# A change to a kernel

A Trainium2 kernel in Tile. Each change is traced through the code before it is run; then its result is given, and at the end why.

## The inputs

The reference program's inputs, by name, type and shape:

~~~text
L0_attn_x: float32 [16, 256, 128]
L0_attn_Wq: float32 [128, 128]
L0_attn_bq: float32 [128]
L0_attn_Wk: float32 [128, 32]
L0_attn_bk: float32 [32]
L0_attn_Wv: float32 [128, 32]
L0_attn_bv: float32 [32]
L0_attn_Wo: float32 [128, 128]
L0_attn_bo: float32 [128]
L0_ffn_gate_w: float32 [8, 128]
L0_ffn_experts_gate_up: float32 [8, 352, 128]
L0_ffn_experts_down: float32 [8, 128, 176]
L0_ffn_shared_gate_w: float32 [352, 128]
L0_ffn_shared_up_w: float32 [352, 128]
L0_ffn_shared_down_w: float32 [128, 352]
L0_ffn_shared_expert_gate_w: float32 [1, 128]
L1_attn_W_DQ: float32 [128, 32]
L1_attn_b_DQ: float32 [32]
L1_attn_W_UQ: float32 [32, 1024]
L1_attn_b_UQ: float32 [1024]
L1_attn_W_DKV: float32 [128, 32]
L1_attn_b_DKV: float32 [32]
L1_attn_W_UK: float32 [32, 1024]
L1_attn_b_UK: float32 [1024]
L1_attn_W_UV: float32 [32, 1024]
L1_attn_b_UV: float32 [1024]
L1_attn_W_QR: float32 [32, 256]
L1_attn_b_QR: float32 [256]
L1_attn_W_KR: float32 [128, 32]
L1_attn_b_KR: float32 [32]
L1_attn_W_O: float32 [1024, 128]
L1_attn_b_O: float32 [128]
L1_ffn_W1: float32 [128, 32]
L1_ffn_b1: float32 [32]
L1_ffn_W2: float32 [32, 8]
L1_ffn_b2: float32 [8]
L1_ffn_Wa: float32 [8, 128, 512]
L1_ffn_Wb: float32 [8, 512, 128]
~~~

## The kernel

This version passes the check below.

~~~python
import math
from contextlib import ExitStack
import concourse.bass as bass
import concourse.tile as tile
from concourse import mybir
from concourse.bass import ds, ts
from concourse.masks import make_identity
from concourse._compat import with_exitstack
F32 = mybir.dt.float32
I32 = mybir.dt.int32
AF = mybir.ActivationFunctionType
ALU = mybir.AluOpType
AX = mybir.AxisListType
PSUM = bass.MemoryType.PSUM
P = 128
D = 128
SEQ = 256
TB = 512
NB = TB // SEQ
NTT = TB // P
NST = SEQ // P
EPS = 1e-5
E0, I0, SI0, K0 = 8, 176, 352, 2
R0 = E0 * I0 + SI0
NK0 = (R0 + P - 1) // P
H0, G0, J0, HD0 = 16, 4, 4, 8
SCALE0 = HD0 ** 0.5
H1, DK1, DR1, DC1 = 8, 128, 32, 32
NQ1 = DC1 + DR1
SCALE1 = 1.0 / math.sqrt(DK1 + DR1)
Z1, FF1, RH1, K1 = 8, 512, 32, 3
NF1 = FF1 // P
@with_exitstack
def macaron_kernel(ctx: ExitStack, tc: tile.TileContext, a: dict, out: bass.AP):
    nc = tc.nc
    x = a["x"]
    NT = x.shape[0]
    NBLK = NT // TB
    cpool = ctx.enter_context(tc.tile_pool(name="const", bufs=1))
    small = ctx.enter_context(tc.tile_pool(name="small", bufs=3))
    pre = ctx.enter_context(tc.tile_pool(name="pre", bufs=2))
    wpool = ctx.enter_context(tc.tile_pool(name="zonew", bufs=9))
    psa = ctx.enter_context(tc.tile_pool(name="psa", bufs=2, space=PSUM))
    psb = ctx.enter_context(tc.tile_pool(name="psb", bufs=4, space=PSUM))
    def pa(shape):
        return psa.tile(shape, F32, tag="pa", name="pa")
    def pb(shape):
        return psb.tile(shape, F32, tag="pb", name="pb")
    xs = []
    for t in range(NBLK):
        xt = cpool.tile([P, NTT, D], F32, tag=f"x{t}", name=f"x{t}")
        nc.sync.dma_start(xt, x[ts(t, TB), :].rearrange("(i p) f -> p i f", p=P))
        xs.append(xt)
    def load(name, shape=None, start=0):
        src = a[name]
        t = cpool.tile(list(shape or src.shape), F32, tag=name, name=name)
        nc.gpsimd.dma_start(t[start : start + src.shape[0]], src)
        return t
    def load_rows(name):
        src = a[name]
        t = cpool.tile([P, src.shape[0]], F32, tag=name, name=name)
        nc.gpsimd.dma_start(t, src.partition_broadcast(P))
        return t
    ident = cpool.tile([P, P], F32, tag="ident", name="ident")
    make_identity(nc, ident)
    below = cpool.tile([P, E0, E0], F32, tag="below", name="below")
    nc.vector.memset(below, 0.0)
    for i in range(1, E0):
        nc.vector.memset(below[:, i, 0:i], 1.0)
    w_rt = load("w_rt")
    w_gu = cpool.tile([P, 2 * R0], F32, tag="w_gu", name="w_gu")
    for p in range(E0 // 2 + 1):
        cols = slice(p * 4 * I0, (p + 1) * 4 * I0)
        nc.gpsimd.dma_start(w_gu[:, cols], a["w_gu"][:, cols])
    w_dn = load("w_dn")
    w_q0, w_k0, w_v0, w_o0 = load("w_q0"), load("w_k0"), load("w_v0"), load("w_o0")
    b_q0, b_k0 = load("b_q0"), load("b_k0")
    b_v0, b_o0 = load_rows("b_v0"), load_rows("b_o0")
    w_r1, b_r1, w_r2, b_r2 = load("w_r1"), load("b_r1"), load("w_r2"), load_rows("b_r2")
    iota8 = cpool.tile([P, K1, Z1], F32, tag="iota8", name="iota8")
    ranks = cpool.tile([P, K1, Z1], F32, tag="ranks", name="ranks")
    for e in range(Z1):
        nc.vector.memset(iota8[:, :, e], float(e))
    for k in range(K1):
        nc.vector.memset(ranks[:, k, :], float(k))
    w_dq, b_dq = load("w_dq"), load("b_dq")
    w_dk, b_dk, b_dv = load("w_dk"), load("b_dk"), load_rows("b_dv")
    mq = cpool.tile([P, 2, NQ1 + 2], F32, tag="mq", name="mq")
    nc.vector.memset(mq[:, :, NQ1 + 1 : NQ1 + 2], 0.0)
    nc.gpsimd.dma_start(mq[:, :, DC1 : 2 * DC1], a["w_qr"])
    b_mq = cpool.tile([NQ1 + 2, H1], F32, tag="b_mq", name="b_mq")
    nc.vector.memset(b_mq[NQ1 : NQ1 + 2], 0.0)
    nc.gpsimd.dma_start(b_mq[DC1 : 2 * DC1], a["b_qr"])
    w_vo = cpool.tile([P, 2, D], F32, tag="w_vo", name="w_vo")
    b_vo = cpool.tile([P, D], F32, tag="b_vo", name="b_vo")
    ones = cpool.tile([P, DC1], F32, tag="ones", name="ones")
    nc.gpsimd.memset(ones, 1.0)
    def mla_weights(once):
        def load1(name):
            t = once.tile(list(a[name].shape), F32, tag=name, name=name)
            nc.gpsimd.dma_start(t, a[name])
            return t
        w_uq, w_uk, w_uv = load1("w_uq"), load1("w_uk"), load1("w_uv")
        b_uv, w_o1 = load1("b_uv"), load1("w_o1")
        b_o1 = once.tile([P, D], F32, tag="b_o1", name="b_o1")
        nc.gpsimd.dma_start(b_o1, a["b_o1"].partition_broadcast(P))
        b_uvx = once.tile([P, H1, P], F32, tag="b_uvx", name="b_uvx")
        pm = pb([P, 2, DC1 + 1])
        for h in range(H1):
            nc.tensor.matmul(
                pm[ts(h % 4, DC1), h // 4, :],
                w_uq[:, h, 0:DC1],
                w_uk[:, h, :],
                start=True,
                stop=True,
            )
        nc.vector.tensor_copy(mq[:, :, 0:DC1], pm[:, :, 0:DC1])
        nc.vector.tensor_copy(mq[:, :, NQ1 : NQ1 + 1], pm[:, :, DC1 : DC1 + 1])
        pm = pb([DC1 + 1, H1])
        for h in range(H1):
            nc.tensor.matmul(
                pm[:, h : h + 1],
                w_uk[:, h, :],
                w_uq[:, h, DC1 : DC1 + 1],
                start=True,
                stop=True,
            )
        nc.vector.tensor_copy(b_mq[0:DC1], pm[0:DC1])
        nc.vector.tensor_copy(b_mq[NQ1 : NQ1 + 1], pm[DC1 : DC1 + 1])
        pw = pb([P, 2, D])
        for h in range(H1):
            c, e = divmod(h, 2)
            nc.tensor.matmul(
                pw[ts(c, DC1), e, :], w_uv[:, h, :], w_o1[:, h, :], start=True, stop=True
            )
        nc.vector.tensor_copy(w_vo, pw)
        nc.vector.tensor_copy(b_uvx, b_uv.unsqueeze(2).to_broadcast([P, H1, P]))
        pv = pb([P, D])
        for h in range(H1):
            nc.tensor.matmul(
                pv, b_uvx[:, h, :], w_o1[:, h, :], start=(h == 0), stop=(h == H1 - 1)
            )
        nc.vector.tensor_tensor(b_vo, pv, b_o1, ALU.add)
    def transpose4(src, dst):
        pt = pb([P, NTT, P])
        for i in range(NTT):
            nc.tensor.transpose(pt[:, i, :], src[:, i, :], ident)
        nc.vector.tensor_copy(dst, pt.rearrange("p i f -> p (i f)"))
    def layernorm(t):
        xt = xs[t]
        st = small.tile([P, NTT, 6], F32, name="ln_st")
        mv = small.tile([P, NTT, 2], F32, name="ln_mv")
        for i in range(NTT):
            nc.vector.bn_stats(st[:, i, :], xt[:, i, :])
            nc.vector.bn_aggr(mv[:, i, :], st[:, i, :])
        var = small.tile([P, NTT], F32, name="ln_var")
        nc.vector.tensor_scalar(var, mv[:, :, 1], EPS, None, ALU.add)
        sd = small.tile([P, NTT], F32, name="ln_sd")
        nc.scalar.activation(sd, var, AF.Sqrt)
        y = small.tile([P, NTT], F32, name="ln_y")
        nc.vector.reciprocal(y, sd)
        z = small.tile([P, NTT], F32, name="ln_z")
        nc.vector.tensor_tensor(z, y, y, ALU.mult)
        nc.vector.tensor_tensor(z, z, var, ALU.mult)
        nc.vector.tensor_scalar(z, z, -0.5, 1.5, ALU.mult, ALU.add)
        nc.vector.tensor_tensor(y, y, z, ALU.mult)
        xn = pre.tile([P, NTT, D], F32, name="xn")
        for i in range(NTT):
            nc.vector.tensor_scalar(
                xn[:, i, :], xt[:, i, :], mv[:, i, 0:1], y[:, i : i + 1], ALU.subtract, ALU.mult
            )
        xnT = pre.tile([P, TB], F32, name="xnT")
        transpose4(xn, xnT)
        return xnT
    def softmax(dst, logits, n):
        shape = [P, n, E0]
        m = small.tile([P, n], F32, name="sm_m")
        nc.vector.tensor_reduce(m, logits, AX.X, ALU.max)
        ex = small.tile(shape, F32, name="sm_e")
        nc.vector.tensor_tensor(ex, logits, m.unsqueeze(2).to_broadcast(shape), ALU.subtract)
        nc.scalar.activation(ex, ex, AF.Exp)
        s = small.tile([P, n], F32, name="sm_s")
        nc.vector.tensor_reduce(s, ex, AX.X, ALU.add)
        nc.vector.reciprocal(s, s)
        nc.vector.tensor_tensor(dst, ex, s.unsqueeze(2).to_broadcast(shape), ALU.mult)
    def rank_of(s, n):
        shape = [P, n, E0, E0]
        s_j = s.unsqueeze(2).to_broadcast(shape)
        s_i = s.unsqueeze(3).to_broadcast(shape)
        eq = small.tile(shape, F32, name="kt_eq")
        nc.vector.tensor_tensor(eq, s_j, s_i, ALU.is_equal)
        nc.vector.tensor_tensor(eq, eq, below.unsqueeze(1).to_broadcast(shape), ALU.mult)
        gt = small.tile(shape, F32, name="kt_gt")
        nc.vector.tensor_tensor(gt, s_j, s_i, ALU.is_gt)
        nc.vector.tensor_tensor(gt, gt, eq, ALU.add)
        rank = small.tile([P, n, E0], F32, name="kt_rank")
        nc.vector.tensor_reduce(rank, gt, AX.X, ALU.add)
        return rank
    def keep_top(dst, s, n, k):
        rank = rank_of(s, n)
        nc.vector.tensor_scalar(rank, rank, float(k), None, ALU.is_lt)
        nc.vector.tensor_tensor(dst, rank, s, ALU.mult)
    def add_half(t, yT):
        py = pb([P, NTT, D])
        for i in range(NTT):
            nc.tensor.transpose(py[:, i, :], yT[:, ts(i, P)], ident)
        nc.vector.scalar_tensor_tensor(
            xs[t].rearrange("p i f -> p (i f)"),
            py.rearrange("p i f -> p (i f)"),
            0.5,
            xs[t].rearrange("p i f -> p (i f)"),
            ALU.mult,
            ALU.add,
        )
    def tick(seqs, phases, n):
        for phase, lag in phases:
            if 0 <= n - lag < len(seqs):
                phase(seqs[n - lag])
    def moe_pre(t):
        xnT = layernorm(t)
        lg = pb([P, NTT, E0 + 1])
        for i in range(NTT):
            nc.tensor.matmul(lg[:, i, :], xnT[:, ts(i, P)], w_rt, start=True, stop=True)
        sc = small.tile([P, NTT, E0], F32, name="moe_sc")
        softmax(sc, lg[:, :, 0:E0], NTT)
        w = small.tile([P, NTT, E0], F32, name="moe_w")
        keep_top(w, sc, NTT, K0)
        ws = small.tile([P, NTT], F32, name="moe_ws")
        nc.vector.tensor_copy(ws, lg[:, :, E0])
        nc.scalar.activation(ws, ws, AF.Exp, scale=-1.0)
        nc.vector.tensor_scalar(ws, ws, 1.0, None, ALU.add)
        nc.vector.reciprocal(ws, ws)
        return xnT, w, ws
    def moe(pool, t, xnT, w, ws):
        hT = pool.tile([P, NK0, TB], F32, name="hT", bufs=2)
        def up(i):
            h = pool.tile([P, R0], F32, name="h", bufs=2)
            lhsT = xnT[:, ts(i, P)]
            for p in range(E0 // 2 + 1):
                ps = pa([P, 2, TB])
                for c in range(2):
                    nc.tensor.matmul(
                        ps[:, c, 0 : 2 * I0],
                        lhsT,
                        w_gu[:, ts(2 * p + c, 2 * I0)],
                        start=True,
                        stop=True,
                    )
                sg = pool.tile([P, 2, I0], F32, name="sg", bufs=3)
                if p < E0 // 2:
                    nc.scalar.activation(sg, ps[:, :, 0:I0], AF.Silu)
                    for c in range(2):
                        e = 2 * p + c
                        nc.vector.scalar_tensor_tensor(
                            h[:, ts(e, I0)],
                            sg[:, c, :],
                            w[:, i, e : e + 1],
                            ps[:, c, I0 : 2 * I0],
                            ALU.mult,
                            ALU.mult,
                        )
                else:
                    sgf = sg.rearrange("p c f -> p (c f)")
                    nc.scalar.activation(sgf, ps[:, 0, 0:SI0], AF.Silu)
                    nc.vector.scalar_tensor_tensor(
                        h[:, E0 * I0 : R0],
                        sgf,
                        ws[:, i : i + 1],
                        ps[:, 1, 0:SI0],
                        ALU.mult,
                        ALU.mult,
                    )
            return h
        def turn(i, h):
            for k0 in range(0, NK0, 4):
                ks = range(k0, min(k0 + 4, NK0))
                pt = pb([P, 4, P])
                for k in ks:
                    n = min(P, R0 - k * P)
                    nc.tensor.transpose(pt[0:n, k - k0, :], h[:, k * P : k * P + n], ident)
                whole = [k for k in ks if (k + 1) * P <= R0]
                dst = hT[:, k0 : k0 + len(whole), ts(i, P)]
                copy = nc.vector.tensor_copy if (k0 // 4) % 2 == 0 else nc.scalar.copy
                copy(dst, pt[:, 0 : len(whole), :])
                for k in ks:
                    if k not in whole:
                        n = R0 - k * P
                        copy(hT[0:n, k, ts(i, P)], pt[0:n, k - k0, :])
        last = None
        for i in range(NTT):
            h = up(i)
            if last is not None:
                turn(*last)
            last = (i, h)
        turn(*last)
        py = pb([P, TB])
        for k in range(NK0):
            n = min(P, R0 - k * P)
            nc.tensor.matmul(
                py, w_dn[0:n, k, :], hT[0:n, k, :], start=(k == 0), stop=(k == NK0 - 1)
            )
        yT = pool.tile([P, TB], F32, name="yT", bufs=2)
        nc.scalar.copy(yT, py)
        add_half(t, yT)
    def gqa_pre(t):
        return (layernorm(t),)
    def gqa(pool, t, xnT):
        xt = xs[t]
        nc.gpsimd.tensor_tensor(
            xt, xt, b_o0.unsqueeze(1).to_broadcast([P, NTT, D]), ALU.add
        )
        qT = pool.tile([P, TB], F32, name="qT", bufs=2)
        pq = pb([P, TB])
        nc.tensor.matmul(pq, w_q0, xnT, start=True, stop=True)
        nc.vector.tensor_scalar(qT, pq, b_q0, 1.0 / SCALE0, ALU.add, ALU.mult)
        kT = pool.tile([P, J0, TB], F32, name="kT", bufs=2)
        for j0 in range(0, J0, 2):
            pk = pa([P, 2, TB])
            for j in range(2):
                nc.tensor.matmul(pk[:, j, :], w_k0[:, j0 + j, :], xnT, start=True, stop=True)
            for j in range(2):
                nc.scalar.activation(
                    kT[:, j0 + j, :], pk[:, j, :], AF.Identity, bias=b_k0[:, j0 + j : j0 + j + 1]
                )
        v = pool.tile([P, NTT, TB], F32, name="v", bufs=2)
        for i in range(NTT):
            pv = pb([P, TB])
            nc.tensor.matmul(pv, xnT[:, ts(i, P)], w_v0, start=True, stop=True)
            nc.vector.tensor_tensor(v[:, i, :], pv, b_v0, ALU.add)
        def weights(b, g, sums):
            rows = slice(32 * g, 32 * g + 32)
            pr = []
            for st in range(NST):
                sc = pa([P, J0, SEQ])
                for j0 in range(0, J0, 2):
                    nc.tensor.matmul(
                        sc[:, j0 : j0 + 2, :],
                        qT[rows, ts(b * NST + st, P)],
                        kT[rows, j0 : j0 + 2, ts(b, SEQ)],
                        start=True,
                        stop=True,
                    )
                nm = small.tile([P, J0], F32, name="nm0", bufs=4)
                nc.vector.tensor_reduce(nm, sc, AX.X, ALU.max, negate=True)
                p = pool.tile([P, J0, SEQ], F32, name="p", bufs=4)
                for j in range(J0):
                    h = g * J0 + j
                    nc.scalar.activation(
                        p[:, j, :],
                        sc[:, j, :],
                        AF.Exp,
                        bias=nm[:, j : j + 1],
                        accum_out=sums[:, st, h : h + 1],
                    )
                pr.append(p)
            return pr
        def values(b, g, pr, po):
            rows = slice(32 * g, 32 * g + 32)
            pT = pool.tile([P, J0 * NST, SEQ], F32, name="pT", bufs=2)
            for st in range(NST):
                for half in range(2):
                    pt = pb([P, 2, NST, P])
                    for j in range(2):
                        for s in range(NST):
                            nc.tensor.transpose(
                                pt[:, j, s, :], pr[st][:, 2 * half + j, ts(s, P)], ident
                            )
                    dst = pT[:, ts(half, 4), ts(st, P)]
                    src = pt.rearrange("p j s q -> p (j s) q")
                    if half == 0:
                        nc.vector.tensor_copy(dst, src)
                    else:
                        nc.scalar.copy(dst, src)
            for n in range(J0 * NST):
                j, s = divmod(n, NST)
                nc.tensor.matmul(
                    po[rows, :],
                    v[:, b * NST + s, g * P + j * 32 : g * P + j * 32 + 32],
                    pT[:, n, :],
                    start=(n == 0),
                    stop=(n == J0 * NST - 1),
                )
        def finish(b, sums, po):
            rs = small.tile([P, NST, H0], F32, name="rs0")
            nc.vector.reciprocal(rs, sums)
            rx = small.tile([P, NST, H0, HD0], F32, name="rx0")
            nc.vector.tensor_copy(rx, rs.unsqueeze(3).to_broadcast([P, NST, H0, HD0]))
            pr = pb([P, NST, P])
            for st in range(NST):
                nc.tensor.transpose(
                    pr[:, st, :], rx[:, st].rearrange("p h d -> p (h d)"), ident
                )
            rT = pool.tile([P, SEQ], F32, name="rT", bufs=2)
            nc.scalar.copy(rT, pr.rearrange("p s q -> p (s q)"))
            oT = pool.tile([P, SEQ], F32, name="oT", bufs=2)
            nc.vector.tensor_tensor(oT, po, rT, ALU.mult)
            py = pb([P, NST, D])
            for st in range(NST):
                nc.tensor.matmul(py[:, st, :], oT[:, ts(st, P)], w_o0, start=True, stop=True)
            dst = xt[:, ts(b, NST), :]
            nc.vector.tensor_tensor(dst, dst, py, ALU.add)
        for b in range(NB):
            sums = small.tile([P, NST, H0], F32, name="sums0")
            po = pb([P, SEQ])
            last = None
            for g in range(G0):
                pr = weights(b, g, sums)
                if last is not None:
                    values(b, *last, po)
                last = (g, pr)
            values(b, *last, po)
            finish(b, sums, po)
    def zones_pre(t):
        xnT = layernorm(t)
        pooled = small.tile([P, NB], F32, name="pooled")
        nc.vector.tensor_reduce(
            pooled, xnT.rearrange("p (b s) -> p b s", b=NB), AX.X, ALU.add
        )
        ph = pb([RH1, NB])
        nc.tensor.matmul(ph, w_r1, pooled, start=True, stop=True)
        hr = small.tile([RH1, NB], F32, name="hr")
        nc.scalar.activation(hr, ph, AF.Tanh, bias=b_r1, scale=1.0 / SEQ)
        hx = small.tile([RH1, NB, P], F32, name="hx")
        nc.vector.tensor_copy(hx, hr.unsqueeze(2).to_broadcast([RH1, NB, P]))
        pl = pb([P, NB, Z1])
        for b in range(NB):
            nc.tensor.matmul(pl[:, b, :], hx[:, b, :], w_r2, start=True, stop=True)
        lg = small.tile([P, NB, Z1], F32, name="zone_lg")
        nc.vector.tensor_tensor(
            lg, pl, b_r2.unsqueeze(1).to_broadcast([P, NB, Z1]), ALU.add
        )
        sc = small.tile([P, NB, Z1], F32, name="zone_sc")
        softmax(sc, lg, NB)
        rank = rank_of(sc, NB)
        w = small.tile([P, NB, K1], F32, name="zone_w")
        zi = small.tile([P, NB, K1], F32, name="zone_zi")
        shape = [P, K1, Z1]
        for b in range(NB):
            eq = small.tile(shape, F32, name="zone_eq")
            nc.vector.tensor_tensor(
                eq, rank[:, b, :].unsqueeze(1).to_broadcast(shape), ranks, ALU.is_equal
            )
            pick = small.tile(shape, F32, name="zone_pick")
            nc.vector.tensor_tensor(pick, eq, iota8, ALU.mult)
            nc.vector.tensor_reduce(zi[:, b, :], pick, AX.X, ALU.add)
            nc.vector.tensor_tensor(
                pick, eq, sc[:, b, :].unsqueeze(1).to_broadcast(shape), ALU.mult
            )
            nc.vector.tensor_reduce(w[:, b, :], pick, AX.X, ALU.add)
        number = small.tile([P, NB, K1], I32, name="zone_no")
        nc.vector.tensor_copy(number, zi)
        mats = []
        for b in range(NB):
            for k in range(K1):
                e = nc.sync.value_load(number[0:1, b, k : k + 1], min_val=0, max_val=Z1 - 1)
                m = wpool.tile([P, 2, FF1], F32, name="zone_m")
                nc.sync.dma_start(m, a["w_z"][ds(e, 1)].rearrange("o p c f -> p (o c) f"))
                mats.append(m)
        tot = small.tile([P, NB], F32, name="zone_tot")
        nc.vector.tensor_reduce(tot, w, AX.X, ALU.add)
        nc.vector.reciprocal(tot, tot)
        nc.vector.tensor_tensor(w, w, tot.unsqueeze(2).to_broadcast([P, NB, K1]), ALU.mult)
        return xnT, w, mats
    def zones(pool, t, xnT, w, mats):
        res = pool.tile([P, TB], F32, name="zres", bufs=2)
        acc = {b: xnT[:, ts(b, SEQ)] for b in range(NB)}
        def up(b, k):
            ps = pa([P, NF1, SEQ])
            for f in range(NF1):
                nc.tensor.matmul(
                    ps[:, f, :],
                    mats[b * K1 + k][:, 0, ts(f, P)],
                    xnT[:, ts(b, SEQ)],
                    start=True,
                    stop=True,
                )
            h = pool.tile([P, NF1, SEQ], F32, name="zh", bufs=4)
            nc.scalar.activation(h, ps, AF.Gelu_apprx_tanh)
            return h
        def down(b, k, h):
            pz = pb([P, SEQ])
            for f in range(NF1):
                nc.tensor.matmul(
                    pz,
                    mats[b * K1 + k][:, 1, ts(f, P)],
                    h[:, f, :],
                    start=(f == 0),
                    stop=(f == NF1 - 1),
                )
            if k == K1 - 1:
                new = res[:, ts(b, SEQ)]
            else:
                new = pool.tile([P, SEQ], F32, name="acc", bufs=4)
            nc.vector.scalar_tensor_tensor(
                new, pz, w[:, b, k : k + 1], acc[b], ALU.mult, ALU.add
            )
            acc[b] = new
        last = None
        for b in range(NB):
            for k in range(K1):
                h = up(b, k)
                if last is not None:
                    down(*last)
                last = (b, k, h)
        down(*last)
        add_half(t, res)
    def mla_pre(t):
        return (layernorm(t),)
    mla_seqs = []
    mla_tiles = []
    def mla(pool, t, xnT):
        xt = xs[t]
        nc.gpsimd.tensor_tensor(
            xt, xt, b_vo.unsqueeze(1).to_broadcast([P, NTT, D]), ALU.add
        )
        if t < 2:
            qa = pool.tile([P, H1, TB], F32, tag=f"qa{t}", name=f"qa{t}", bufs=1)
            (nc.vector, nc.gpsimd)[t].memset(qa[NQ1:P], 0.0)
            kt = pool.tile([P, TB], F32, tag=f"kt{t}", name=f"kt{t}", bufs=1)
            nc.vector.memset(kt[NQ1:P], 0.0)
            nc.vector.memset(kt[NQ1 : NQ1 + 2], 1.0)
            mla_tiles.append((qa, kt))
        qa, kt = mla_tiles[t % 2]
        cq = pool.tile([P, TB], F32, name="cq", bufs=2)
        pc = pb([P, TB])
        nc.tensor.matmul(pc, w_dq, xnT, start=True, stop=True)
        nc.vector.tensor_scalar(cq, pc, b_dq, None, ALU.add)
        pk = pb([NQ1, TB])
        nc.tensor.matmul(pk, w_dk, xnT, start=True, stop=True)
        nc.scalar.activation(kt[0:NQ1, :], pk, AF.Identity, bias=b_dk)
        cv = pool.tile([P, NTT, DC1], F32, name="cv", bufs=2)
        pv = pb([P, NTT, DC1])
        for i in range(NTT):
            nc.tensor.matmul(
                pv[:, i, :], xnT[:, ts(i, P)], w_dk[:, 0:DC1], start=True, stop=True
            )
        nc.vector.tensor_tensor(
            cv, pv, b_dv.unsqueeze(1).to_broadcast([P, NTT, DC1]), ALU.add
        )
        for half in range(2):
            pq = [pa([NQ1 + 2, 2, TB]) for _ in range(2)]
            for r in range(4):
                rows = ts(r, DC1)
                nc.tensor.matmul(
                    pq[r // 2][:, r % 2, :], mq[rows, half, :], cq[rows, :], start=True, stop=True
                )
            for r in range(4):
                h = 4 * half + r
                src, bias = pq[r // 2][:, r % 2, :], b_mq[:, h : h + 1]
                if r % 2 == 0:
                    nc.vector.tensor_scalar(qa[0 : NQ1 + 2, h, :], src, bias, None, ALU.add)
                else:
                    nc.scalar.activation(qa[0 : NQ1 + 2, h, :], src, AF.Identity, bias=bias)
        def largest(q):
            b = q["b"]
            nm = small.tile([P, NST, H1], F32, name="nm1", bufs=3)
            for st in range(NST):
                for h0 in range(0, H1, 4):
                    sc = pa([P, 4, SEQ])
                    for h in range(4):
                        nc.tensor.matmul(
                            sc[:, h, :],
                            qa[:, h0 + h, ts(b * NST + st, P)],
                            kt[:, ts(b, SEQ)],
                            start=True,
                            stop=True,
                        )
                    nc.vector.tensor_reduce(
                        nm[:, st, h0 : h0 + 4], sc, AX.X, ALU.max, negate=True
                    )
            pn = pb([H1, NST, P])
            for st in range(NST):
                nc.tensor.transpose(pn[:, st, :], nm[:, st, :], ident)
            nmT = small.tile([H1, SEQ], F32, name="nmT1", bufs=3)
            nc.vector.tensor_copy(nmT, pn.rearrange("h s q -> h (s q)"))
            nc.sync.dma_start(qa[NQ1 + 1 : NQ1 + 2, :, ts(b, SEQ)], nmT)
        def weights(q):
            b, kt, qa = q["b"], q["kt"], q["qa"]
            pT = q["pool"].tile([P, NST, H1, SEQ], F32, name="pT1", bufs=2)
            for s in range(NST):
                for h0 in range(0, H1, 4):
                    sc = pa([P, 4, SEQ])
                    for h in range(0, 4, 2):
                        nc.tensor.matmul(
                            sc[:, h : h + 2, :],
                            kt[:, ts(b * NST + s, P)],
                            qa[:, h0 + h : h0 + h + 2, ts(b, SEQ)],
                            start=True,
                            stop=True,
                        )
                    nc.scalar.activation(pT[:, s, h0 : h0 + 4, :], sc, AF.Exp, scale=SCALE1)
            q["pT"] = pT
        def values(q):
            b, cv, pT = q["b"], q["cv"], q["pT"]
            po, ps = pb([P, 2, SEQ]), pb([P, 2, SEQ])
            for s in range(NST):
                for to, w in ((po, cv[:, b * NST + s, :]), (ps, ones)):
                    for c in range(4):
                        nc.tensor.matmul(
                            to[ts(c, DC1)],
                            w,
                            pT[:, s, 2 * c : 2 * c + 2, :],
                            start=(s == 0),
                            stop=(s == NST - 1),
                        )
            rs = q["pool"].tile([P, 2, SEQ], F32, name="rs1", bufs=2)
            nc.vector.reciprocal(rs, ps)
            oT = q["pool"].tile([P, 2, SEQ], F32, name="oT1", bufs=2)
            nc.vector.tensor_tensor(oT, po, rs, ALU.mult)
            q["oT"] = oT
        def project(q):
            oT = q["oT"]
            py = pb([P, NST, D])
            for st in range(NST):
                for e in range(2):
                    nc.tensor.matmul(
                        py[:, st, :],
                        oT[:, e, ts(st, P)],
                        w_vo[:, e, :],
                        start=(e == 0),
                        stop=(e == 1),
                    )
            dst = q["xt"][:, ts(q["b"], NST), :]
            nc.vector.tensor_tensor(dst, dst, py, ALU.add)
        phases = [(largest, 0), (project, 3), (weights, 1), (values, 2)]
        for b in range(NB):
            mla_seqs.append(dict(b=b, kt=kt, qa=qa, cv=cv, xt=xt, pool=pool))
            tick(mla_seqs, phases, len(mla_seqs) - 1)
        if t == NBLK - 1:
            for n in range(3):
                tick(mla_seqs, phases, len(mla_seqs) + n)
    stages = [
        (moe_pre, moe),
        (gqa_pre, gqa),
        (moe_pre, moe),
        (zones_pre, zones),
        (mla_pre, mla),
        (zones_pre, zones),
    ]
    steps = [(s, t) for s in range(len(stages)) for t in range(NBLK)]
    ready = stages[0][0](0)
    pool_ctx = None
    for n, (s, t) in enumerate(steps):
        if t == 0:
            if pool_ctx is not None:
                pool_ctx.__exit__(None, None, None)
            if s == 1:
                with tc.tile_pool(name="once", bufs=1, reuse_waits="tile") as once:
                    mla_weights(once)
            pool_ctx = tc.tile_pool(name=f"stage{s}", bufs=2, reuse_waits="tile")
            pool = pool_ctx.__enter__()
        now = ready
        if n + 1 < len(steps):
            s1, t1 = steps[n + 1]
            ready = stages[s1][0](t1)
        stages[s][1](pool, t, *now)
        if s == len(stages) - 1:
            nc.sync.dma_start(out[ts(t, TB), :].rearrange("(i p) f -> p i f", p=P), xs[t])
    pool_ctx.__exit__(None, None, None)
def _layout(inputs):
    import numpy as np
    g = {k: np.asarray(v) for k, v in inputs.items()}
    f32 = np.float32
    a = {"x": g["L0_attn_x"].reshape(-1, D)}
    gu = g["L0_ffn_experts_gate_up"].reshape(E0 * 2 * I0, D)
    rows = np.concatenate([gu, g["L0_ffn_shared_gate_w"], g["L0_ffn_shared_up_w"]])
    a["w_gu"] = rows.T
    down = np.zeros((NK0 * P, D), f32)
    down[: E0 * I0] = g["L0_ffn_experts_down"].transpose(0, 2, 1).reshape(E0 * I0, D)
    down[E0 * I0 : R0] = g["L0_ffn_shared_down_w"].T
    a["w_dn"] = down.reshape(NK0, P, D).transpose(1, 0, 2)
    a["w_rt"] = np.concatenate([g["L0_ffn_gate_w"], g["L0_ffn_shared_expert_gate_w"]]).T
    a["w_q0"] = g["L0_attn_Wq"]
    a["b_q0"] = g["L0_attn_bq"].reshape(P, 1)
    wk = g["L0_attn_Wk"].reshape(D, G0, HD0)
    bk = g["L0_attn_bk"].reshape(G0, HD0)
    wv = g["L0_attn_Wv"].reshape(D, G0, HD0)
    bv = g["L0_attn_bv"].reshape(G0, HD0)
    k_w = np.zeros((D, J0, G0, J0, HD0), f32)
    k_b = np.zeros((G0, J0, HD0, J0), f32)
    v_w = np.zeros((D, G0, J0, J0, HD0), f32)
    v_b = np.zeros((G0, J0, J0, HD0), f32)
    for j in range(J0):
        k_w[:, j, :, j] = wk
        k_b[:, j, :, j] = bk
        v_w[:, :, j, j] = wv
        v_b[:, j, j] = bv
    a["w_k0"] = k_w.reshape(D, J0, P)
    a["b_k0"] = k_b.reshape(P, J0)
    a["w_v0"] = v_w.reshape(D, TB)
    a["b_v0"] = v_b.reshape(TB)
    a["w_o0"] = g["L0_attn_Wo"].reshape(J0, G0, HD0, D).transpose(1, 0, 2, 3).reshape(P, D)
    a["b_o0"] = g["L0_attn_bo"]
    a["w_r1"] = g["L1_ffn_W1"]
    a["b_r1"] = g["L1_ffn_b1"].reshape(RH1, 1)
    a["w_r2"] = g["L1_ffn_W2"]
    a["b_r2"] = g["L1_ffn_b2"]
    wb = g["L1_ffn_Wb"].reshape(Z1, NF1, P, D).transpose(0, 2, 1, 3).reshape(Z1, P, FF1)
    a["w_z"] = np.stack([g["L1_ffn_Wa"], wb], axis=2)
    def heads(w, b):
        w = np.concatenate([w, b[None]])
        return w.reshape(-1, H1, DK1).transpose(2, 1, 0)
    a["w_dq"] = np.tile(g["L1_attn_W_DQ"], (1, 4))
    a["b_dq"] = np.tile(g["L1_attn_b_DQ"], 4).reshape(P, 1)
    a["w_dk"] = np.concatenate([g["L1_attn_W_DKV"], g["L1_attn_W_KR"]], axis=1)
    a["b_dk"] = np.concatenate([g["L1_attn_b_DKV"], g["L1_attn_b_KR"]]).reshape(NQ1, 1)
    a["b_dv"] = g["L1_attn_b_DKV"]
    a["w_uq"] = heads(g["L1_attn_W_UQ"], g["L1_attn_b_UQ"])
    a["w_uk"] = heads(g["L1_attn_W_UK"], g["L1_attn_b_UK"])
    qr = g["L1_attn_W_QR"].reshape(DC1, 2, 4, DR1)
    a["w_qr"] = qr.transpose(2, 0, 1, 3).reshape(P, 2, DR1)
    a["b_qr"] = g["L1_attn_b_QR"].reshape(H1, DR1).T
    a["w_uv"] = g["L1_attn_W_UV"].reshape(DC1, H1, DK1).transpose(2, 1, 0)
    a["b_uv"] = g["L1_attn_b_UV"].reshape(H1, DK1).T
    a["w_o1"] = g["L1_attn_W_O"].reshape(H1, DK1, D).transpose(1, 0, 2)
    a["b_o1"] = g["L1_attn_b_O"]
    return {k: np.ascontiguousarray(v) for k, v in a.items()}
def kernel(**inputs):
    import concourse.bacc as _bacc
    from concourse.bass_utils import run_bass_kernel_spmd as _run
    shape = inputs["L0_attn_x"].shape
    nc = _bacc.Bacc("TRN2", target_bir_lowering=False, num_devices=1)
    arrays, args = {}, {}
    for name, arr in _layout(inputs).items():
        arrays[f"in_{name}_dram"] = arr
        args[name] = nc.dram_tensor(
            f"in_{name}_dram", arr.shape, mybir.dt.from_np(arr.dtype), kind="ExternalInput"
        ).ap()
    n = math.prod(shape[:-1])
    out = nc.dram_tensor("out_0_dram", (n, shape[-1]), F32, kind="ExternalOutput").ap()
    with tile.TileContext(nc) as tc:
        macaron_kernel(tc, args, out)
    r = _run(nc, [arrays], core_ids=[0])
    return r.results[0]["out_0_dram"].reshape(shape)
~~~

## The check

Each version is built for the chip and then run in the instruction-level simulator with its race detector on. The run must end, and the outputs must be finite and agree with the reference within bounds. A version can fail by a data race, a semaphore race, a deadlock, NaN or inf, wrong values, a read of memory that it has not written, or a refusal by the build. The simulator fills memory that was never written with NaN and refuses most reads of bytes that still belong to an earlier tile. Tile gives a tile its slot at its first write; tiles of one tag take their slots in the order in which the code first writes them, while other ready work may be reordered; a deadlock over slots is found when the kernel is built. The race detector takes semaphore waits and drains, with what follows from them, as order. Queue order serves between TensorE's matmuls and transposes, except in the row-tile case below; on another engine it does not order a compute instruction's write after an earlier compute instruction's read, whatever the distance. It also counts as data races, when nothing orders them, two engines on one PSUM bank and 32-partition quadrant, reads included; two matmuls from different row tiles of one tiling mode into one bank and quadrant; and two Pool instructions in which different Q7 cores both read or both write the same 16 partitions, the cores being counted from each operand's start partition. A wait on an engine's compute instruction covers its earlier compute instructions. Most reads of SBUF or PSUM bytes last written under another tensor's name are refused, padding included.

## Change 1, to the kernel above

~~~diff
--- before.py
+++ after.py
@@ -40,10 +40,10 @@
     small = ctx.enter_context(tc.tile_pool(name="small", bufs=3))
     pre = ctx.enter_context(tc.tile_pool(name="pre", bufs=2))
     wpool = ctx.enter_context(tc.tile_pool(name="zonew", bufs=9))
-    psa = ctx.enter_context(tc.tile_pool(name="psa", bufs=2, space=PSUM))
-    psb = ctx.enter_context(tc.tile_pool(name="psb", bufs=4, space=PSUM))
-    def pa(shape):
-        return psa.tile(shape, F32, tag="pa", name="pa")
+    psb = ctx.enter_context(tc.tile_pool(name="psb", bufs=2, space=PSUM))
+    psum = {}
+    def pa(shape, kind="pa"):
+        return psum[kind].tile(shape, F32, tag=kind, name=kind)
     def pb(shape):
         return psb.tile(shape, F32, tag="pb", name="pb")
     xs = []
@@ -75,6 +75,8 @@
     w_dn = load("w_dn")
     w_q0, w_k0, w_v0, w_o0 = load("w_q0"), load("w_k0"), load("w_v0"), load("w_o0")
     b_q0, b_k0 = load("b_q0"), load("b_k0")
+    b_qs = cpool.tile([P, J0], F32, tag="b_qs", name="b_qs")
+    nc.vector.tensor_scalar(b_qs, b_q0, 1.0 / SCALE0, None, ALU.mult)
     b_v0, b_o0 = load_rows("b_v0"), load_rows("b_o0")
     w_r1, b_r1, w_r2, b_r2 = load("w_r1"), load("b_r1"), load("w_r2"), load_rows("b_r2")
     iota8 = cpool.tile([P, K1, Z1], F32, tag="iota8", name="iota8")
@@ -155,10 +157,9 @@
             nc.vector.bn_aggr(mv[:, i, :], st[:, i, :])
         var = small.tile([P, NTT], F32, name="ln_var")
         nc.vector.tensor_scalar(var, mv[:, :, 1], EPS, None, ALU.add)
-        sd = small.tile([P, NTT], F32, name="ln_sd")
-        nc.scalar.activation(sd, var, AF.Sqrt)
         y = small.tile([P, NTT], F32, name="ln_y")
-        nc.vector.reciprocal(y, sd)
+        nc.scalar.activation(y, var, AF.Ln)
+        nc.scalar.activation(y, y, AF.Exp, scale=-0.5)
         z = small.tile([P, NTT], F32, name="ln_z")
         nc.vector.tensor_tensor(z, y, y, ALU.mult)
         nc.vector.tensor_tensor(z, z, var, ALU.mult)
@@ -304,112 +305,170 @@
         add_half(t, yT)
     def gqa_pre(t):
         return (layernorm(t),)
+    gqa_seqs = []
     def gqa(pool, t, xnT):
         xt = xs[t]
         nc.gpsimd.tensor_tensor(
             xt, xt, b_o0.unsqueeze(1).to_broadcast([P, NTT, D]), ALU.add
         )
-        qT = pool.tile([P, TB], F32, name="qT", bufs=2)
-        pq = pb([P, TB])
-        nc.tensor.matmul(pq, w_q0, xnT, start=True, stop=True)
-        nc.vector.tensor_scalar(qT, pq, b_q0, 1.0 / SCALE0, ALU.add, ALU.mult)
-        kT = pool.tile([P, J0, TB], F32, name="kT", bufs=2)
-        for j0 in range(0, J0, 2):
-            pk = pa([P, 2, TB])
+        kt = pool.tile([P, TB], F32, name="kT", bufs=2)
+        pk = pb([P, TB])
+        nc.tensor.matmul(pk, w_k0, xnT, start=True, stop=True)
+        nc.scalar.activation(kt, pk, AF.Identity, bias=b_k0)
+        qa = pool.tile([P, J0, TB], F32, name="qT", bufs=2)
+        for j in range(J0):
+            pq = pb([P, TB])
+            nc.tensor.matmul(pq, w_q0[:, j, :], xnT, start=True, stop=True)
+            if j % 2 == 0:
+                nc.vector.tensor_scalar(
+                    qa[:, j, :], pq, b_q0[:, j : j + 1], 1.0 / SCALE0, ALU.add, ALU.mult
+                )
+            else:
+                nc.scalar.activation(
+                    qa[:, j, :],
+                    pq,
+                    AF.Identity,
+                    bias=b_qs[:, j : j + 1],
+                    scale=1.0 / SCALE0,
+                )
+        v = pool.tile([P, NTT, P], F32, name="v", bufs=3)
+        pv = pb([P, NTT, P])
+        for i in range(NTT):
+            nc.tensor.matmul(pv[:, i, :], xnT[:, ts(i, P)], w_v0, start=True, stop=True)
+        nc.vector.tensor_tensor(v, pv, b_v0.unsqueeze(1).to_broadcast([P, NTT, P]), ALU.add)
+        def score_unit(q, u):
+            st, g0, j0 = u
+            b, kt, qa = q["b"], q["kt"], q["qa"]
+            sc = pa([P, 2, 2, SEQ], "score")
             for j in range(2):
-                nc.tensor.matmul(pk[:, j, :], w_k0[:, j0 + j, :], xnT, start=True, stop=True)
-            for j in range(2):
-                nc.scalar.activation(
-                    kT[:, j0 + j, :], pk[:, j, :], AF.Identity, bias=b_k0[:, j0 + j : j0 + j + 1]
-                )
-        v = pool.tile([P, NTT, TB], F32, name="v", bufs=2)
-        for i in range(NTT):
-            pv = pb([P, TB])
-            nc.tensor.matmul(pv, xnT[:, ts(i, P)], w_v0, start=True, stop=True)
-            nc.vector.tensor_tensor(v[:, i, :], pv, b_v0, ALU.add)
-        def weights(b, g, sums):
-            rows = slice(32 * g, 32 * g + 32)
-            pr = []
-            for st in range(NST):
-                sc = pa([P, J0, SEQ])
-                for j0 in range(0, J0, 2):
+                for g in range(2):
+                    rows = ts(g0 + g, 32)
                     nc.tensor.matmul(
-                        sc[:, j0 : j0 + 2, :],
-                        qT[rows, ts(b * NST + st, P)],
-                        kT[rows, j0 : j0 + 2, ts(b, SEQ)],
+                        sc[:, g, j, :],
+                        qa[rows, j0 + j, ts(b * NST + st, P)],
+                        kt[rows, ts(b, SEQ)],
                         start=True,
                         stop=True,
                     )
-                nm = small.tile([P, J0], F32, name="nm0", bufs=4)
-                nc.vector.tensor_reduce(nm, sc, AX.X, ALU.max, negate=True)
-                p = pool.tile([P, J0, SEQ], F32, name="p", bufs=4)
+                if j == 0:
+                    yield
+            nc.vector.tensor_reduce(
+                q["nm"][:, st, g0 : g0 + 2, j0 : j0 + 2], sc, AX.X, ALU.max, negate=True
+            )
+            yield
+        def exp_unit(q, u):
+            s, g0, half, j = u
+            b, kt, qa = q["b"], q["kt"], q["qa"]
+            sc = pa([P, 2, SEQ], "exp")
+            for g in range(2):
+                rows = ts(g0 + g, 32)
+                nc.tensor.matmul(
+                    sc[:, g],
+                    kt[rows, ts(b * NST + s, P)],
+                    qa[rows, 2 * half + j, ts(b, SEQ)],
+                    start=True,
+                    stop=True,
+                )
+            nc.scalar.activation(
+                q["pT", half][:, s, g0 : g0 + 2, ts(j, SEQ)], sc, AF.Exp
+            )
+        def units(half, new, old):
+            if new is not None and half == 0:
+                new["nm"] = small.tile([P, NST, G0, J0], F32, name="nm0", bufs=3)
+            if old is not None:
+                old["pT", half] = old["pool"].tile(
+                    [P, NST, G0, 2 * SEQ], F32, name="pT", bufs=3
+                )
+            for s in range(NST):
+                for g0 in range(0, G0, 2):
+                    score = new and score_unit(new, (s, G0 - 2 - g0, 2 * half))
+                    for j in range(2):
+                        if score is not None:
+                            next(score)
+                        if old is not None:
+                            exp_unit(old, (s, g0, half, j))
+        def send_largest(q):
+            b, qa, nm = q["b"], q["qa"], q["nm"]
+            pn = pb([H0, NST, P])
+            for st in range(NST):
+                nc.tensor.transpose(
+                    pn[:, st, :], nm[:, st].rearrange("p g j -> p (g j)"), ident
+                )
+            nmT = small.tile([H0, SEQ], F32, name="nmT0", bufs=3)
+            nc.vector.tensor_copy(nmT, pn.rearrange("h s q -> h (s q)"))
+            for g in range(G0):
+                r = 32 * g + HD0
+                nc.sync.dma_start(qa[r : r + 1, :, ts(b, SEQ)], nmT[ts(g, J0), :])
+        def values(q, half):
+            b, v, pT = q["b"], q["v"], q["pT", half]
+            if half == 0:
+                q["ov"] = q["pool"].tile([P, J0, SEQ], F32, name="ov", bufs=2)
+            po = pb([P, 2, SEQ])
+            for s in range(NST):
+                for g in range(G0):
+                    nc.tensor.matmul(
+                        po[ts(g, 32)],
+                        v[:, b * NST + s, ts(g, 32)],
+                        pT[:, s, g, :],
+                        start=(s == 0),
+                        stop=(s == NST - 1),
+                    )
+            copy = nc.vector.tensor_copy if half == 0 else nc.scalar.copy
+            copy(q["ov"][:, ts(half, 2), :], po)
+        def over_sums(q):
+            on = q["pool"].tile([P, NST, J0, G0, HD0], F32, name="on", bufs=2)
+            for st in range(NST):
+                pt = pb([P, J0, G0, 32])
                 for j in range(J0):
-                    h = g * J0 + j
-                    nc.scalar.activation(
-                        p[:, j, :],
-                        sc[:, j, :],
-                        AF.Exp,
-                        bias=nm[:, j : j + 1],
-                        accum_out=sums[:, st, h : h + 1],
+                    nc.tensor.transpose(
+                        pt[:, j].rearrange("p g f -> p (g f)"), q["ov"][:, j, ts(st, P)], ident
                     )
-                pr.append(p)
-            return pr
-        def values(b, g, pr, po):
-            rows = slice(32 * g, 32 * g + 32)
-            pT = pool.tile([P, J0 * NST, SEQ], F32, name="pT", bufs=2)
-            for st in range(NST):
-                for half in range(2):
-                    pt = pb([P, 2, NST, P])
-                    for j in range(2):
-                        for s in range(NST):
-                            nc.tensor.transpose(
-                                pt[:, j, s, :], pr[st][:, 2 * half + j, ts(s, P)], ident
-                            )
-                    dst = pT[:, ts(half, 4), ts(st, P)]
-                    src = pt.rearrange("p j s q -> p (j s) q")
-                    if half == 0:
-                        nc.vector.tensor_copy(dst, src)
-                    else:
-                        nc.scalar.copy(dst, src)
-            for n in range(J0 * NST):
-                j, s = divmod(n, NST)
-                nc.tensor.matmul(
-                    po[rows, :],
-                    v[:, b * NST + s, g * P + j * 32 : g * P + j * 32 + 32],
-                    pT[:, n, :],
-                    start=(n == 0),
-                    stop=(n == J0 * NST - 1),
-                )
-        def finish(b, sums, po):
-            rs = small.tile([P, NST, H0], F32, name="rs0")
-            nc.vector.reciprocal(rs, sums)
-            rx = small.tile([P, NST, H0, HD0], F32, name="rx0")
-            nc.vector.tensor_copy(rx, rs.unsqueeze(3).to_broadcast([P, NST, H0, HD0]))
+                rs = small.tile([P, J0, G0], F32, name="rs0")
+                nc.vector.reciprocal(rs, pt[:, :, :, HD0])
+                nc.vector.tensor_tensor(
+                    on[:, st],
+                    pt[:, :, :, 0:HD0],
+                    rs.unsqueeze(3).to_broadcast([P, J0, G0, HD0]),
+                    ALU.mult,
+                )
+            q["on"] = on
+        def turned(q):
             pr = pb([P, NST, P])
             for st in range(NST):
                 nc.tensor.transpose(
-                    pr[:, st, :], rx[:, st].rearrange("p h d -> p (h d)"), ident
-                )
-            rT = pool.tile([P, SEQ], F32, name="rT", bufs=2)
-            nc.scalar.copy(rT, pr.rearrange("p s q -> p (s q)"))
-            oT = pool.tile([P, SEQ], F32, name="oT", bufs=2)
-            nc.vector.tensor_tensor(oT, po, rT, ALU.mult)
+                    pr[:, st, :], q["on"][:, st].rearrange("p j g d -> p (j g d)"), ident
+                )
+            oT = q["pool"].tile([P, NST, P], F32, name="oT", bufs=2)
+            nc.scalar.copy(oT, pr)
+            q["oT"] = oT
+        def project(q):
             py = pb([P, NST, D])
             for st in range(NST):
-                nc.tensor.matmul(py[:, st, :], oT[:, ts(st, P)], w_o0, start=True, stop=True)
-            dst = xt[:, ts(b, NST), :]
+                nc.tensor.matmul(py[:, st, :], q["oT"][:, st, :], w_o0, start=True, stop=True)
+            dst = q["xt"][:, ts(q["b"], NST), :]
             nc.vector.tensor_tensor(dst, dst, py, ALU.add)
+        def at(n):
+            return gqa_seqs[n] if 0 <= n < len(gqa_seqs) else None
+        def step(n):
+            new, old, older, oldest = at(n), at(n - 2), at(n - 3), at(n - 4)
+            for half in range(2):
+                units(half, new, old)
+                if half == 0 and oldest is not None:
+                    turned(oldest)
+                if older is not None:
+                    values(older, half)
+            if oldest is not None:
+                project(oldest)
+            if new is not None:
+                send_largest(new)
+            if older is not None:
+                over_sums(older)
         for b in range(NB):
-            sums = small.tile([P, NST, H0], F32, name="sums0")
-            po = pb([P, SEQ])
-            last = None
-            for g in range(G0):
-                pr = weights(b, g, sums)
-                if last is not None:
-                    values(b, *last, po)
-                last = (g, pr)
-            values(b, *last, po)
-            finish(b, sums, po)
+            gqa_seqs.append(dict(b=b, kt=kt, qa=qa, v=v, xt=xt, pool=pool))
+            step(len(gqa_seqs) - 1)
+        if t == NBLK - 1:
+            for n in range(4):
+                step(len(gqa_seqs) + n)
     def zones_pre(t):
         xnT = layernorm(t)
         pooled = small.tile([P, NB], F32, name="pooled")
@@ -592,7 +651,7 @@
             q["pT"] = pT
         def values(q):
             b, cv, pT = q["b"], q["cv"], q["pT"]
-            po, ps = pb([P, 2, SEQ]), pb([P, 2, SEQ])
+            po, ps = pa([P, 2, SEQ], "values"), pa([P, 2, SEQ], "values")
             for s in range(NST):
                 for to, w in ((po, cv[:, b * NST + s, :]), (ps, ones)):
                     for c in range(4):
@@ -630,25 +689,31 @@
             for n in range(3):
                 tick(mla_seqs, phases, len(mla_seqs) + n)
     stages = [
-        (moe_pre, moe),
-        (gqa_pre, gqa),
-        (moe_pre, moe),
-        (zones_pre, zones),
-        (mla_pre, mla),
-        (zones_pre, zones),
+        (moe_pre, moe, dict(pa=3)),
+        (gqa_pre, gqa, dict(score=2, exp=2)),
+        (moe_pre, moe, dict(pa=3)),
+        (zones_pre, zones, dict(pa=3)),
+        (mla_pre, mla, dict(pa=2, values=2)),
+        (zones_pre, zones, dict(pa=3)),
     ]
     steps = [(s, t) for s in range(len(stages)) for t in range(NBLK)]
     ready = stages[0][0](0)
-    pool_ctx = None
+    stage_ctx = None
     for n, (s, t) in enumerate(steps):
         if t == 0:
-            if pool_ctx is not None:
-                pool_ctx.__exit__(None, None, None)
+            if stage_ctx is not None:
+                stage_ctx.close()
             if s == 1:
                 with tc.tile_pool(name="once", bufs=1, reuse_waits="tile") as once:
                     mla_weights(once)
-            pool_ctx = tc.tile_pool(name=f"stage{s}", bufs=2, reuse_waits="tile")
-            pool = pool_ctx.__enter__()
+            stage_ctx = ExitStack()
+            pool = stage_ctx.enter_context(
+                tc.tile_pool(name=f"stage{s}", bufs=2, reuse_waits="tile")
+            )
+            for kind, bufs in stages[s][2].items():
+                psum[kind] = stage_ctx.enter_context(
+                    tc.tile_pool(name=f"{kind}{s}", bufs=bufs, space=PSUM, reuse_waits="tile")
+                )
         now = ready
         if n + 1 < len(steps):
             s1, t1 = steps[n + 1]
@@ -656,7 +721,7 @@
         stages[s][1](pool, t, *now)
         if s == len(stages) - 1:
             nc.sync.dma_start(out[ts(t, TB), :].rearrange("(i p) f -> p i f", p=P), xs[t])
-    pool_ctx.__exit__(None, None, None)
+    stage_ctx.close()
 def _layout(inputs):
     import numpy as np
     g = {k: np.asarray(v) for k, v in inputs.items()}
@@ -670,26 +735,23 @@
     down[E0 * I0 : R0] = g["L0_ffn_shared_down_w"].T
     a["w_dn"] = down.reshape(NK0, P, D).transpose(1, 0, 2)
     a["w_rt"] = np.concatenate([g["L0_ffn_gate_w"], g["L0_ffn_shared_expert_gate_w"]]).T
-    a["w_q0"] = g["L0_attn_Wq"]
-    a["b_q0"] = g["L0_attn_bq"].reshape(P, 1)
-    wk = g["L0_attn_Wk"].reshape(D, G0, HD0)
-    bk = g["L0_attn_bk"].reshape(G0, HD0)
-    wv = g["L0_attn_Wv"].reshape(D, G0, HD0)
-    bv = g["L0_attn_bv"].reshape(G0, HD0)
-    k_w = np.zeros((D, J0, G0, J0, HD0), f32)
-    k_b = np.zeros((G0, J0, HD0, J0), f32)
-    v_w = np.zeros((D, G0, J0, J0, HD0), f32)
-    v_b = np.zeros((G0, J0, J0, HD0), f32)
-    for j in range(J0):
-        k_w[:, j, :, j] = wk
-        k_b[:, j, :, j] = bk
-        v_w[:, :, j, j] = wv
-        v_b[:, j, j] = bv
-    a["w_k0"] = k_w.reshape(D, J0, P)
-    a["b_k0"] = k_b.reshape(P, J0)
-    a["w_v0"] = v_w.reshape(D, TB)
-    a["b_v0"] = v_b.reshape(TB)
-    a["w_o0"] = g["L0_attn_Wo"].reshape(J0, G0, HD0, D).transpose(1, 0, 2, 3).reshape(P, D)
+    def columns(w, heads):
+        out = np.zeros((w.shape[0], G0, 32), f32)
+        out[:, :, :HD0] = w.reshape(w.shape[0], -1, HD0)[:, heads]
+        return out.reshape(w.shape[0], P)
+    each = np.arange(G0)
+    wq, bq = g["L0_attn_Wq"], g["L0_attn_bq"][None]
+    a["w_q0"] = np.stack([columns(wq, each * J0 + j) for j in range(J0)], axis=1)
+    a["b_q0"] = np.concatenate([columns(bq, each * J0 + j) for j in range(J0)]).T
+    a["w_k0"] = columns(g["L0_attn_Wk"], each)
+    b_k = columns(g["L0_attn_bk"][None], each).reshape(G0, 32)
+    b_k[:, HD0] = 1.0
+    a["b_k0"] = b_k.reshape(P, 1)
+    a["w_v0"] = columns(g["L0_attn_Wv"], each)
+    b_v = columns(g["L0_attn_bv"][None], each).reshape(G0, 32)
+    b_v[:, HD0] = 1.0
+    a["b_v0"] = b_v.reshape(P)
+    a["w_o0"] = g["L0_attn_Wo"]
     a["b_o0"] = g["L0_attn_bo"]
     a["w_r1"] = g["L1_ffn_W1"]
     a["b_r1"] = g["L1_ffn_b1"].reshape(RH1, 1)
~~~

### Trace

1. Hunks in order.
 - Pools: `psa` goes, `psb` drops from 4 to 2 buffers, and `pa(shape, kind)` draws from a per-stage dict `psum`.
 - `b_qs`: a new [128,4] constant, `b_q0` scaled by 1/SCALE0.
 - `layernorm`: Sqrt plus reciprocal become Ln, then Exp with scale -0.5, into `ln_y`.
 - `gqa`: rewritten as a pipeline over sequences: tags `kT`, `qT`, `v`, `pT`, `ov`, `on`, `oT`, `nm0`, `nmT0`; PSUM kinds `score` and `exp`.
 - MLA `values`: `po`, `ps` move to kind `values`.
 - Stages: each carries a PSUM dict; an `ExitStack` opens and closes its pools.
 - `_layout`: padded 32-column groups per kv head, a ones column at HD0, plain `Wo`.

2. Does PSUM fit eight banks? `psb` holds 2 tiles of at most 2 KiB: 2 banks. With `pa=3`, tiles of `[P, 2, TB]` take 2 banks each: 6, total 8. GQA: `score` is 2·2·256·4 = 4096 bytes, 2 banks × 2 = 4; `exp` is 2·256·4 = 2048 bytes, 1 bank × 2 = 2; total 8. MLA: `pa=2` gives 4, `values=2` gives 2, total 8. It fits exactly.

3. Are two `pb` slots enough? `moe` finishes each `turn` before `py`; `mla_weights` copies every tile before the next one; `gqa` evacuates `pk`, each `pq` and `pv` in turn. In `step`, `turned`, `values`, `project`, `send_largest` and `over_sums` each copy out what they take. MLA `values` needs two tiles together, and both come from its own two slots. No cycle of slots appears.

4. Layernorm: `y` = exp(-0.5·ln(var)), with `var` at least EPS, so Ln is finite. The Newton step z = 1.5 - 0.5·y²·var still refines it. The activation in place on `y` is element for element.

5. Shapes of the new weights. `w_q0` is a stack on axis 1: [128,4,128], so `w_q0[:, j, :]` is [128,128]. `b_q0` is four [1,128] rows concatenated and transposed: [128,4]. `b_k0` is [128,1], `w_v0` [128,128], `b_v0` [128]. The odd-j activation computes pq/SCALE0 + b_q/SCALE0 through `b_qs`, matching the even-j (pq + b)/SCALE0. `b_qs` is written after the load of `b_q0`. These close.

6. Values of the scheme. Row 32g+8 of `kt` is 0 + 1.0; the same row of `qa` is 0 until the DMA. Scores therefore carry no shift, and the later exp product adds -max. `nm` is [st, g, j], transposed to row 4g+j; `nmT[ts(g, J0), :]` is [4,256], sent to `qa[r : r + 1, :, ts(b, SEQ)]` = [1,4,256]. `v` column 8 of each group is 1, so `ov` row 32g+8 is the sum and `pt[:, :, :, HD0]` reads it. `on` is ordered (j, g, d). The removed code permuted `Wo` from (j, g) to (g, j) for rows in g-major order, so plain `Wo` fits j-major rows. This closes.

7. Generator trips. In `units`, each s and g0 makes one `score_unit`; j=0 runs it to the first `yield` (two matmuls), j=1 runs the other two and the reduce. With `new` None, `score` is None. Over half 0,1, s 0,1 and g0 0,2, u = (s, 2-g0, 2·half) covers `nm` fully. Good.

8. Slots across steps. At step n, `pT` of n-3 holds two slots and (n-2, half 0) takes the third. `values(older, 0)` then frees one, and (n-2, half 1) takes it: three suffice. `qT` has 2 buffers: block t overwrites block t-2, whose last sequence 2t-3 was `old` at step 2t-1, before block t begins. `v` has 3: block t overwrites t-3, last sequence 2t-5, `older` at step 2t-2. `ov` lives one step, and `on` is read in the next step. `nm0` is consumed in its own step. The tail runs n = N..N+3, so `oldest` reaches N-1. No cycle.

9. Row tiles in `score_unit`. `rows = ts(g0 + g, 32)`: K is 32, so the matmul starts at SBUF partition 32(g0+g), a row tile of its own. The output `sc[:, g, j, :]` begins at float 512g + 256j: g picks the bank, j the half of that bank. For g0=2, bank 0 takes only row tile 64 and bank 1 only row tile 96. Each bank sees one row tile per tile instance. Reuse of a slot by the other g0 goes through the VectorE reduce. This is clean.

10. Row tiles in `exp_unit`, by the same question. `sc = pa([P, 2, SEQ], "exp")` is 512 floats: one bank. `sc[:, g]` is floats 0..255 for g=0 and 256..511 for g=1: same bank, all four quadrants. `rows = ts(g0 + g, 32)`: for u = (0,0,0,0), g=0 reads `kt[0:32]` and `qa[0:32]` (row tile 0), and g=1 reads partitions 32:64 (row tile 32). At g0=2 the row tiles are 64 and 96. So one bank receives matmuls from two row tiles of the 32-row mode.

11. Does anything order that pair? They follow each other on TensorE, and the only reader, `nc.scalar.activation(..., sc, AF.Exp)`, comes after both. Tile gives two TensorE instructions queue order only, and the check does not count queue order across row tiles. The Trainium skill's PSUM page says different row tiles may not access one bank at the same time, that software must synchronise them, and that measured cases raise PSUM_COLLISION. An incidental wait between the two would need g=1 to require something g=0 does not: both read the same `kt` and the same sequence's `qa`. Row 32(g0+g)+8 comes from a separate DMA per g, so the second matmul may wait on its own DMA. That is a wait for a DMA and covers no TensorE instruction. The pair stays unordered on every `exp_unit`, 2·2·2·2 = 16 times per sequence.

12. Remaining places. `values` in `gqa` writes `po[ts(g, 32)]` with K=128: different column tiles in disjoint quadrants, one row tile. Each group has its own start in its own quadrant. MLA's `pq` keeps each r in its own bank (`[.., 2, TB]`). MLA `values` uses column tiles too. Transposes and `project` have K=128. Operands are legal: `tensor_tensor` in `over_sums` has one PSUM input, and GpSimd touches SBUF only.

13. Weighing. Shapes, slots, banks and arithmetic hold, so the build and numeric routes look clear. The certain fault is the pair in `exp_unit`, two row tiles into one bank and quadrant with nothing between. It arises at the first `exp_unit`, in the GQA stage at step 2. The forecast is a data race of the PSUM bank kind.

Verdict before the run: it fails with a data race (chance of passing: 5 in 100).

### Result

The version failed with a data race.

~~~text
PsumBankConflict: PSUM bank conflict (core 0): PE WRITE(exp_3065) and the earlier PE WRITE(exp_3065) both use PSUM bank 6, partitions 0-31, and nothing orders them: the earlier instruction is PE instruction #1097 and engine PE is only synchronized with PE instructions through #1083. PSUM collision: two Tensor Engine matmuls from different row tiles (stationary operands at SBUF partitions 0 and 32, tiling mode 32x128) write the same PSUM bank quadrant (partitions 0-127 and 0-127) without ordering. The PE array runs different row tiles of one tiling mode concurrently; on trn2 this is NRT error 1004 (PSUM_COLLISION) at 4 or more fp32 columns per matmul and silently wrong sums at 1-2 columns.
Prior Instruction I-3066 :  PE Matmult wait:S[DMAHW0_49]>=32 out=[dt.float32@exp_3065_set:[[512, 128], [1, 256]]] in=[dt.float32@qT_2867_set:[[2048, 32], [1, 256]], dt.float32@kT_2863_set:[[512, 32], [1, 128]]] start_tensor_calc=True stop_tensor_calc=True tile_size=(32, 128) tile_position=(0, 0)  update:S[PE_49]++1
Current Instruction I-3067 :  PE Matmult wait:S[DMAHW1_49]>=32 out=[dt.float32@exp_3065_set+256:[[512, 128], [1, 256]]] in=[dt.float32@qT_2867_set+65536:[[2048, 32], [1, 256]], dt.float32@kT_2863_set+16384:[[512, 32], [1, 128]]] start_tensor_calc=True stop_tensor_calc=True tile_size=(32, 128) tile_position=(32, 0)  update:S[PE_49]++1
~~~

## Trying a fix

Steps 10 and 11 found this fault. `I-3066` and `I-3067` are the two `g` matmuls of `exp_unit`: stationary partitions 0 and 32, output offsets 0 and `+256` of `exp_3065`, hence one bank, 6. Each exp tile needs a single row tile within the eight banks.

~~~diff
--- before.py
+++ after.py
@@ -358,18 +358,17 @@
             yield
         def exp_unit(q, u):
-            s, g0, half, j = u
+            s, g, half = u
             b, kt, qa = q["b"], q["kt"], q["qa"]
             sc = pa([P, 2, SEQ], "exp")
-            for g in range(2):
-                rows = ts(g0 + g, 32)
-                nc.tensor.matmul(
-                    sc[:, g],
-                    kt[rows, ts(b * NST + s, P)],
-                    qa[rows, 2 * half + j, ts(b, SEQ)],
-                    start=True,
-                    stop=True,
-                )
+            rows = ts(g, 32)
+            nc.tensor.matmul(
+                sc,
+                kt[rows, ts(b * NST + s, P)],
+                qa[rows, 2 * half : 2 * half + 2, ts(b, SEQ)],
+                start=True,
+                stop=True,
+            )
             nc.scalar.activation(
-                q["pT", half][:, s, g0 : g0 + 2, ts(j, SEQ)], sc, AF.Exp
+                q["pT", half][:, s, g, :], sc.rearrange("p j q -> p (j q)"), AF.Exp
             )
         def units(half, new, old):
@@ -387,5 +386,5 @@
                             next(score)
                         if old is not None:
-                            exp_unit(old, (s, g0, half, j))
+                            exp_unit(old, (s, g0 + j, half))
         def send_largest(q):
             b, qa, nm = q["b"], q["qa"], q["nm"]
~~~

Each exp tile now takes one 512-column matmul from one row tile. Reuse of its slot passes through the ScalarE read, so row tiles in one bank are ordered. The calls with `g0 + j` cover all four groups and both query heads of each half, so `pT` is complete. PSUM stays at eight banks. The remaining risk is a fault that the early stop hid, such as a later race in the pipeline or in the changed MLA pools. Chance of passing: 86 in 100.

The patched version passed the check.

The run confirms that the patched version passes the check; it was not run on a chip. The patch cures the fault: each exp tile is now written by one matmul from one row tile. It gives up the adjacent pair of row tiles inside one exp tile. Neighbouring groups now use separate exp tiles, and the `score`/`exp` interleaving and the bank counts stay. `score_unit` needs no mending, since its `g` already picks the bank.

## Why change 1 failed

The rule is in the message and on the Trainium skill's PSUM page: different row tiles of one tiling mode may not write one bank and quadrant unsynchronised.

In the earlier passing kernel, `weights(b, g, sums)` used one `g` per `sc`, which protected its 32-row matmuls.

A chip would be harmed: each matmul writes 256 columns, and the page measured error 1004 from 4 up (not run here).

The trace in hindsight. The forecast before the first run was right, by the true cause. Steps 10 and 11 decided it, and their conclusion holds.

Step 11's words that the DMA wait "covers no TensorE instruction" are false. The DMA sends `nmT`, which is copied from `pn`, which TensorE transposes filled; the wait therefore covers those earlier PE instructions. It still does not reach the first matmul of the pair, so the conclusion stands.

The count of 16 `exp_unit` calls per sequence holds (2·2·2·2). The failing run settles that the separate DMA waits do not order the pair, but it stopped too early to test the values of steps 4 to 6. The patched version leaves those lines as they were, and its outputs agreed with the reference within the check's bounds.

To carry over. When a change packs matmuls with operands of fewer than 128 rows from different start partitions into one PSUM tile, work out each output's bank. Two row tiles of one tiling mode in one bank and quadrant need an order from waits or drains that covers the first matmul, and TensorE queue order is not one.
